# A change to a kernel

A Trainium2 kernel in raw Bass. Each change is traced through the code before it is run; then its result is given, and at the end why.

## The inputs

From the reference program:

~~~python
kernel_name = 'mk_flamingo_gated_d1_seqx_r2_1c6727'
~~~

The reference program's inputs, by name, type and shape:

~~~text
x: float32 [4, 1024, 512]
ctx_1024: float32 [4, 64, 512]
g_xattn: float32 [1]
g_ffn: float32 [1]
L0_xattn_w_q: float32 [512, 1024]
L0_xattn_w_k: float32 [512, 1024]
L0_xattn_w_v: float32 [512, 1024]
L0_xattn_w_o: float32 [1024, 512]
L0_ffn_w_gate: float32 [1536, 512]
L0_ffn_w_up: float32 [1536, 512]
L0_ffn_w_down: float32 [512, 1536]
~~~

## The kernel

This version passes the check below. Parts that the changes do not touch are left out, as marked.

~~~python
from contextlib import ExitStack
import concourse.bass as bass
# ... lines 3 to 9 stand in the diff
ACT = mybir.ActivationFunctionType
X = mybir.AxisListType.X
RMAX = bass.bass_isa.ReduceOp.max
P = 128
B, S, H = 4, 1024, 512
CK = 64
HEADS, HD = 16, 64
INNER = HEADS * HD
I = 1536
TOK = B * S
KT = H // P
PAIRS = HEADS // 2
IT = I // P
QT = TOK // P
BQ = S // P
FT = TOK // 512
# ... lines 26 to 32 left out
LEAD = {}
def at(sem, base, n):
    assert n + LEAD[sem.name] >= 1, (sem.name, n)
    return sem, base + (n + LEAD[sem.name])
def head_starts(pool, sems):
    for s in sems:
        if LEAD[s.name]:
            pool.sem_inc(s, LEAD[s.name])
def flamingo_block(nc, x, ctx, g_xattn, g_ffn, w_q, w_k, w_v, w_o, w_gate, w_up, w_down, out):
    xf = x.rearrange("b s d -> (b s) d")
    cf = ctx.rearrange("b s d -> (b s) d")
    of = out.rearrange("b s d -> (b s) d")
    wsc = [[nc.dram_tensor(f"w{n}_{part}", (P, IT * 512), F32).ap() for part in ("hi", "lo")]
           for n in ("gate", "up", "down")]
    x1_d = nc.dram_tensor("x1_d", (TOK, H), F32).ap()
    xn_d = nc.dram_tensor("xn_d", (TOK, H), F32).ap()
    x_d = [nc.dram_tensor(f"xs{part}_d", (FT, P, KT * 512), F32).ap() for part in ("h", "l")]
    gate_d = nc.dram_tensor("gate_d", (QT, P, IT * P), F32).ap()
    up_d = nc.dram_tensor("up_d", (QT, P, IT * P), F32).ap()
    w_src = [w_gate.rearrange("(r c p) k -> r c p k", r=ROUNDS, p=P),
             w_up.rearrange("(r c p) k -> r c p k", r=ROUNDS, p=P),
             w_down.rearrange("(r p) (c k) -> r c p k", p=P, c=3)]
    with ExitStack() as top:
        phase_sems = []
        def sb(scope, name, shape, dt):
            return scope.enter_context(nc.sbuf_tensor(name, shape, dt))
        def pb(scope, name, n=512):
            return scope.enter_context(nc.psum_tensor(name, [P, n], F32))
        def sem(name, lead=0):
            s = nc.alloc_semaphore(name=name)
# ... lines 63 to 71 stand in the diff
            nc.all_engine_barrier()
            phase_sems.clear()
        mk = (nc, sb, pb, sem, phase_sems)
        ident = sb(top, "ident", [P, P], F32)
        mask = sb(top, "mask", [P, CK], F32)
        half = sb(top, "half", [P, 2], F32)
        sc = sb(top, "sc", [P, 32], F32)
        xmx = sb(top, "xmx", [P, QT], F32)
        umx = sb(top, "umx", [P, FT * IT], F32)
        fmx = sb(top, "fmx", [P, 8], F32)
        pmx = sb(top, "pmx", [P, 16], F32)
        sci = sb(top, "sci", [P, 2], I16)
        scu = sb(top, "scu", [P, 2], U16)
        (TG_X, TG_F, RAW_X, RAW_F, S_X, INV_X, S_G, INV_G, S_U, INV_U, C_F, S_F2, S_O, C_O, C_OUT,
# ... lines 86 to 91 stand in the diff
                wo = sb(early, "wo", [P, PAIRS, H], F32)
                kT = sb(early, "kT", [P, PAIRS, B * CK], F32)
                vT = sb(early, "vT", [P, PAIRS, B * CK], F32)
            W = [sb(ff, f"W{part}", [P, IT, 512], F32R) for part in ("h", "l")]
# ... lines 96 to 101 left out
            x_pair = [[sb(ff, f"xp{part}{n}", [P, KT, 512], F32R) for part in ("h", "l")] for n in range(2)]
            load_w = [lambda eng, c, d=d, s=s: load_weights(eng, W, d, s, c) for d, s in zip(wsc, w_in)]
            with ExitStack() as rows:
                with ExitStack() as early:
                    kbd = sb(early, "kbd", [P, PAIRS, P], F32)
                    vb = sb(early, "vb", [P, PAIRS, CK], F32)
                xr = [sb(rows, f"xr{n}", [P, 4, H], F32) for n in range(2)]
                with ExitStack() as early:
# ... lines 110 to 124 stand in the diff
    return xn_d[bass.ds(T * 512, 512), :].rearrange("(q p) d -> p q d", p=P)
def turn_rows(pe, banks, rows, ident, kt):
    for q in range(4):
        mm = pe.transpose(banks[kt][:, q * P:(q + 1) * P], rows[:, q, kt * P:(kt + 1) * P], ident[:, :])
    return mm
def load_weights(eng, W, d, w_in, c):
    for part, src in zip(W, d):
# ... lines 132 to 138 stand in the diff
        self.q = [sb(ph, f"{tag}q{n}", [P, 512], I16) for n in range(NJ)]
        self.d = [sb(ph, f"{tag}d{n}", [P, 512], F32) for n in range(NJ)]
        self.hi = [sb(ph, f"{tag}hi{n}", [P, 512], F32R) for n in range(NJ)]
        self.lo = [sb(ph, f"{tag}lo{n}", [P, 512], F32R) for n in range(NJ)]
        self.mx = sb(ph, f"{tag}mx", [P, NJ, NBLK], F32)
        self.s = sb(ph, f"{tag}s", [P, NJ, NBLK], F32)
# ... lines 145 to 151 stand in the diff
        self.deq_done, self.turned, self.lo_done = sem(f"{tag}_deq", NJ), sem(f"{tag}_turned", NJ), sem(f"{tag}_lo", NJ)
def blocks(ap):
    return ap.rearrange("p (b k) -> p b k", k=BLK)
def spread(ap):
    return ap.unsqueeze(2).to_broadcast([P, NBLK, BLK])
def job_load(sp, J, i, q, src):
    sp.wait_ge(*at(J.deq_done, J.R * i, q - J.NJ + 1))
    sp.sem_inc(J.apart, 1)
    sp.dma_start(J.w[q % J.NJ][:, :], src).then_inc(J.loaded[q % J.NJ], 16)
def job_scale(dve, J, i, q):
    n = q % J.NJ
    dve.wait_ge(*at(J.loaded[n], 16 * (J.R // J.NJ) * i, 16 * (q // J.NJ + 1)))
    dve.tensor_reduce(J.mx[:, n, :], blocks(J.w[n][:, :]), X, ALU.max, apply_absolute_value=True).then_inc(J.max_done, 1)
    dve.wait_ge(*at(J.max_done, J.R * i, q + 1))
    dve.tensor_scalar(J.s[:, n, :], J.mx[:, n, :], 1.0 / 7.0, TINY, ALU.mult, ALU.max).then_inc(J.scale_done, 1)
    dve.wait_ge(*at(J.scale_done, J.R * i, q + 1))
    dve.reciprocal(J.inv[:, n, :], J.s[:, n, :]).then_inc(J.inv_done, 1)
def job_divide(pool, J, i, q):
    n = q % J.NJ
    pool.wait_ge(*at(J.inv_done, J.R * i, q + 1))
    pool.tensor_tensor(blocks(J.w[n][:, :]), blocks(J.w[n][:, :]), spread(J.inv[:, n, :]), ALU.mult).then_inc(J.div_done, 1)
def job_integer(dve, J, i, q):
    n = q % J.NJ
    dve.wait_ge(*at(J.div_done, J.R * i, q + 1))
    dve.tensor_scalar(J.q[n][:, :], J.w[n][:, :], 1.0, None, ALU.mult).then_inc(J.int_done, 1)
    dve.wait_ge(*at(J.int_done, J.R * i, q + 1))
    dve.wait_ge(*at(J.turned, J.R * i, q - J.NJ + 1))
    dve.tensor_tensor(blocks(J.d[n][:, :]), blocks(J.q[n][:, :]), spread(J.s[:, n, :]), ALU.mult).then_inc(J.deq_done, 1)
def job_turn(pe, J, i, q, ident):
    n, m = q % J.NJ, q % len(J.bank)
    pe.wait_ge(*at(J.lo_done, J.R * i, q - len(J.bank) + 1))
    pe.wait_ge(*at(J.deq_done, J.R * i, q + 1))
    for kt in range(4):
        mm = pe.transpose(J.bank[m][:, kt * P:(kt + 1) * P], J.d[n][:, kt * P:(kt + 1) * P], ident[:, :])
    mm.then_inc(J.turned, 1)
def job_hi(act, J, i, q):
    n, m = q % J.NJ, q % len(J.bank)
    act.wait_ge(*at(J.stored[n], 32 * (J.R // J.NJ) * i, 32 * (q // J.NJ)))
    act.wait_ge(*at(J.turned, J.R * i, q + 1))
    act.activation(J.hi[n][:, :], J.bank[m][:, :], ACT.Copy).then_inc(J.hi_done, 1)
def job_lo(dve, J, i, q):
    n, m = q % J.NJ, q % len(J.bank)
    dve.wait_ge(*at(J.stored[n], 32 * (J.R // J.NJ) * i, 32 * (q // J.NJ)))
    dve.wait_ge(*at(J.hi_done, J.R * i, q + 1))
    dve.tensor_tensor(J.lo[n][:, :], J.bank[m][:, :], J.hi[n][:, :].bitcast(F32), ALU.subtract).then_inc(J.lo_done, 1)
def job_store(sp, J, i, q, dsts):
    n = q % J.NJ
    sp.wait_ge(*at(J.lo_done, J.R * i, q + 1))
    for part, dst in zip((J.hi[n], J.lo[n]), dsts):
# ... lines 201 to 203 left out
        sp.dma_start(dst, src).then_inc(J.stored[n], 16)
def by_input(w, r, c):
    return [d[:, bass.ds(r * (3 * 512) + c * 512, 512)] for d in w]
def diagonal(act, t, bd, b, done):
    for a in range(2):
        rows = slice(a * 64, a * 64 + 64)
# ... lines 210 to 216 stand in the diff
    wqT, wo, kT, vT, kbd, vb, wk, wv, Ah, Al = shared
    TG_X, TG_F, RAW_X, RAW_F, S_X, INV_X, T0, T1 = cols
    with ExitStack() as ph:
# ... lines 220 to 235 left out
        ssum = sb(ph, "ssum", [P, 2, HEADS], F32)
        srec = sb(ph, "srec", [P, 2, HEADS], F32)
        pT = pb(ph, "pT", 1024)
# ... lines 239 to 245 stand in the diff
            cT = sb(early, "cT", [P, KT, B * CK], F32)
        Vh = sb(ph, "Vh", [P, PAIRS, H], F32R)
        Vl = sb(ph, "Vl", [P, PAIRS, H], F32R)
        pw = [pS[0][:, 0:512], pS[0][:, 512:1024]]
        pk, pv = pS[1][:, 0:512], pS[1][:, 512:1024]
# ... lines 251 to 259 left out
               o_ps x1 stats2 mean2 eps2 rstd2 x2 x2max""".split())
        pT_ps, pTh_done, pTl_done = (sem(n, 16) for n in ("pT_ps", "pTh", "pTl"))
        kbd_set, vb_set = sem("kbd_set"), sem("vb_set")
# ... lines 263 to 270 stand in the diff
        def schedule(eng, step, straight=False):
            for k in range(-2, 3):
                step(0, k, lambda j: j >= 0, False)
# ... lines 274 to 309 left out
        def _(sp):
# ... lines 311 to 315 left out
            sp.dma_start(cx[:, :, :], cf.rearrange("(t p) d -> p t d", p=P)).then_inc(ctx_in, 16)
# ... lines 317 to 330 left out
            def step(b, k, have, jobs):
                j = k - 3
                if have(j):
                    n = j % 2
                    sp.wait_ge(*tile(x1_done, b, j))
                    sp.dma_start(x1_d[bass.ds(S * b + j * P, P), :], x1[n][:, :]).then_inc(x1_out[n], 16)
                    if have(j + BQ):
                        sp.dma_start(xin[j % BQ][:, :], xf[bass.ds(S * b + (j + BQ) * P, P), :]).then_inc(x_in[j % BQ], 16)
                    sp.wait_ge(*tile(x2_done, b, j))
                    sp.dma_start(xn_d[bass.ds(S * b + j * P, P), :], x2[n][:, :]).then_inc(x2_out[n], 16)
                if not jobs and b == B - 1:
                    if k == 3:
                        sp.wait_ge(ch_ps, NCH * B)
                        for n in range(2):
                            sp.wait_ge(*at(J.stored[n], 0, 32 * 12 // J.NJ))
                            sp.wait_ge(*at(x2_out[n], 0, 16 * BQ // 2))
                    if 3 <= k < 7:
                        load_gate(sp, k - 3)
                    if 7 <= k < 9:
                        sp.dma_start(xr[k - 7][:, :, :], four_tiles(xn_d, k - 7)).then_inc(xr_in[k - 7], 16)
                q = job_at(k, jobs, 2)
                if q is not None:
                    job_store(sp, J, b, q, job_dst(b, q))
                q = job_at(k, jobs, 1)
                if q is not None:
# ... lines 356 to 364 stand in the diff
            pool.memset(ident[:, :], 0.0).then_inc(const_set, 1)
            pool.memset(mask[:, :], 0.0).then_inc(const_set, 1)
            pool.memset(half[:, 0:1], -0.5).then_inc(const_set, 1)
            pool.memset(half[:, 1:2], LN_EPS).then_inc(const_set, 1)
            pool.wait_ge(const_set, 4)
            pool.affine_select(out=ident[:, :], in_=ident[:, :], compare_op=ALU.not_equal, fill=1.0,
# ... lines 371 to 377 stand in the diff
                pool.wait_ge(*tile(mean_s, b, j))
                pool.wait_ge(*tile(used, b, j - 2))
                pool.tensor_tensor(rs_[:, n, 0:1], mv_[:, n, 1:2], half[:, 1:2], ALU.add).then_inc(eps_s, 1)
                pool.wait_ge(*at(eps_s, 2 * BQ * b, 2 * j + 1))
                pool.tensor_tensor(rs_[:, n, 1:2], rs_[:, n, 0:1], half[:, 0:1], ALU.pow).then_inc(eps_s, 1)
                pool.wait_ge(*at(eps_s, 2 * BQ * b, 2 * j + 2))
                pool.sem_inc(apart_p, 1)
                pool.tensor_scalar(rs_[:, n, 2:3], mv_[:, n, 0:1], rs_[:, n, 1:2], -1.0, ALU.mult, ALU.mult).then_inc(rstd_s, 1)
            def step(b, k, have, jobs):
# ... lines 387 to 390 left out
                if have(k - 1):
# ... lines 392 to 394 left out
                    pool.tensor_tensor(p3, p3, srec[:, j % 2, :].unsqueeze(2).to_broadcast([P, HEADS, CK]),
                                       ALU.mult).then_inc(prob_done, 1)
# ... lines 397 to 401 left out
        def _(act):
            act.dma_start(RAW_X, g_xattn.unsqueeze(0).to_broadcast([P, 1])).then_inc(g_in, 16)
            act.dma_start(RAW_F, g_ffn.unsqueeze(0).to_broadcast([P, 1])).then_inc(g_in, 16)
            def normal(b, j, to, src, mv_, rs_, done):
                n = j % 2
                act.activation(to[n][:, :], src[:, :], ACT.Identity, bias=rs_[:, n, 2:3], scale=rs_[:, n, 1:2]).then_inc(done, 1)
# ... lines 408 to 485 left out
        def _(dve):
            def chunk_low(b, k, ahead, which, n):
                dve.wait_ge(*at(ch_hi, NCH * b, NCH * ahead + 8 * which + n + 1))
                bank = bank_of(k, which, n)
# ... lines 490 to 635 left out
        def _(pe):
            def keys(b, ahead, n):
# ... lines 638 to 640 left out
                for q in range(4):
                    pair = (n % 2) * 4 + q
# ... lines 643 to 753 left out
            for r in range(ROUNDS):
# ... lines 755 to 758 left out
                for a in range(2):
                    for kt in range(KT):
                        mm = pe.transpose(pw[a][:, kt * P:(kt + 1) * P],
                                          wq[:, kt, (2 * r + a) * P:(2 * r + a + 1) * P], ident[:, :])
                    mm.then_inc(wqT_ps, 1)
            for r in range(ROUNDS):
                project(wv, r, wv_in, [(k_sb, 3 + r)] if r < 2 else [(v_sb, r - 1)], v_ps)
            schedule(pe, step)
            pe.wait_ge(*at(sub_done, 0, QT))
# ... lines 768 to 778 stand in the diff
        xh, xl = ([pair[part] for pair in x_pair] for part in range(2))
        xq = [sb(ph, f"gxq{n}", [P, KT, 512], I16) for n in range(2)]
        gmx = sb(ph, "gmx", [P, 2, FT * IT], F32)
        NS = 4
        stage = [sb(ph, f"gst{n}", [P, 512], F32) for n in range(NS)]
        JR = 6
        NJ = 3
        J = Jobs(mk, ph, "gj", JR, NJ, [pb(ph, "gjbank")])
        pG = [pb(ph, f"gpG{n}") for n in range(3)]
        x_out = [sem(f"g_x_out{n}", 32) for n in range(2)]
        st_out = [sem(f"g_st_out{n}", 16) for n in range(NS)]
        xq_done, xh_done, g_ps, g_neg = (sem(f"g_{n}") for n in ("xq", "xh", "ps", "neg"))
# ... lines 791 to 797 stand in the diff
            q = q % JR
            if isinstance(r, int):
                return w_src[1 + q // 3][r, q % 3, :, :]
            return w_src[1 + q // 3][bass.ds(r, 1), q % 3, :, :].rearrange("a p k -> (a p) k")
        def job_dst(i, q):
            if q < 3:
                return by_input(wsc[1], i, q)
            return [d.rearrange("p (i h) -> p i h", h=H)[:, 4 * (q - 3):4 * (q - 3) + 4, bass.ds(i * P, P)] for d in wsc[2]]
        def turned(i, T, kt):
            return at(xT_ps, 2 * KT * i, KT * (T - 1) + kt + 1)
        def traffic(sp, i, last=False):
            for t in range(2):
# ... lines 810 to 814 left out
                for it in range(IT):
# ... lines 816 to 819 left out
                    sp.dma_start(dst.rearrange("a p k -> (a p) k"), stage[n][:, :]).then_inc(st_out[n], 16)
                    if last and t == 1 and it in (2, 5, 8):
                        c = it // 3
                        for n in range(NJ):
                            sp.wait_ge(*at(J.stored[n], 0, 32 * (2 * c + 1)))
                        load_w[1](sp, c)
                    if it == 6 and not last:
                        src = four_tiles(xn_d, (2 * i + (t + 3)) % FT)
                        sp.wait_ge(*turned(i, t + 1, KT - 1))
                        sp.dma_start(xr[(t + 1) % 2][:, :, :], src).then_inc(xr_in[(t + 1) % 2], 16)
                    if it in (2, 6, 10) and not (last and 3 * t + it // 4 + 2 >= JR):
                        q = 3 * t + it // 4
                        job_load(sp, J, i, q + 2, job_src(i, q + 2))
                    if it in (5, 9, 11):
                        q = 3 * t + (5, 9, 11).index(it)
# ... lines 835 to 853 stand in the diff
            def integer(i, T, kt):
                n = T % 2
                if T:
                    act.wait_ge(*turned(i, T, kt))
                    act.wait_ge(*at(xl_done, 2 * KT * i, KT * (T - 2) + kt + 1))
                act.activation(xq[n][:, kt, :], pX[kt][:, :], ACT.Copy, scale=INV_X).then_inc(xq_done, 1)
            def high(i, T, kt):
                act.wait_ge(*at(xq_done, 2 * KT * i, KT * T + kt + 1))
# ... lines 862 to 868 stand in the diff
                    for it in range(IT):
                        m = IT * t + it
                        n = m % NS
                        act.wait_ge(*at(g_ps, 2 * IT * i, m + 1))
                        act.wait_ge(*at(st_out[n], 32 * IT // NS * i, 16 * (m // NS)))
                        act.wait_ge(*at(g_pos, 2 * IT * i, m - NS + 1))
                        act.activation(stage[n][:, :], pG[m % 3][:, :], ACT.Copy, scale=S_X).then_inc(g_sb, 1)
# ... lines 876 to 882 left out
            with act.Fori(0, FT // 2 - 1) as i:
                evictions(i)
            evictions(FT // 2 - 1, last=True)
        @block.vector
        def _(dve):
            def low(i, T, kt):
# ... lines 889 to 894 stand in the diff
                for t in range(2):
                    for it in range(IT):
                        m = IT * t + it
                        dve.wait_ge(*at(g_sb, 2 * IT * i, m + 1))
                        dve.tensor_reduce(gmx[:, 1, bass.ds(2 * IT * i + m, 1)], stage[m % NS][:, :], X, ALU.min).then_inc(g_neg, 1)
                        dve.tensor_reduce(gmx[:, 0, bass.ds(2 * IT * i + m, 1)], stage[m % NS][:, :], X, ALU.max).then_inc(g_pos, 1)
# ... lines 901 to 912 left out
            dve.wait_ge(*at(g_pos, 0, FT * IT))
            dve.wait_ge(g_neg, FT * IT)
            dve.tensor_reduce(GPOS, gmx[:, 0, :], X, ALU.max).then_inc(red, 1)
            dve.tensor_reduce(GNEG, gmx[:, 1, :], X, ALU.min, negate=True).then_inc(red, 1)
            dve.wait_ge(red, 2)
        @block.gpsimd
        def _(pool):
            head_starts(pool, sems)
# ... lines 921 to 924 left out
        def _(pe):
            def transposes(i, T):
                n = T % 2
                pe.wait_ge(*at(xr_in[n], 16 * i, 16 * (T // 2 + 1)))
                for kt in range(KT):
                    pe.wait_ge(*at(xq_done, 2 * KT * i, KT * (T - 1) + kt + 1))
                    turn_rows(pe, pX, xr[n], ident, kt).then_inc(xT_ps, 1)
            def gates(i, last=False):
                for t in range(2):
                    for it in range(IT):
                        m = IT * t + it
                        if it % 3 == 0:
                            pe.wait_ge(w_in[it // 3], 32)
# ... lines 938 to 942 left out
                        product(pe, pG[m % 3], Wh, Wl, xh[t], xl[t], it, ready).then_inc(g_ps, 1)
                        if it == 3 and not (last and t):
# ... lines 945 to 956 stand in the diff
            ready(kt)
        for Ws, xs in ((Wh, xh), (Wh, xl), (Wl, xh)):
            mm = pe.matmul(ps[:, :], Ws[:, it, kt * P:(kt + 1) * P], xs[:, kt, :],
                           start=(kt == 0 and Ws is Wh and xs is xh), stop=(kt == KT - 1 and Ws is Wl))
# ... lines 961 to 971 stand in the diff
    T0, T1, T2, T3, T4 = tmp
    with ExitStack() as ph:
        Wh, Wl = W
        NS = 3
# ... lines 976 to 982 stand in the diff
        ORDER = [FT - 2, FT - 1, *range(FT - 2)]
        HT = FT // 2
        g_in = [sem(f"u_g_in{n}") for n in range(NG)]
        st_out = [sem(f"u_st_out{n}") for n in range(NS)]
        xp_in = [sem(f"u_xp_in{n}", 16 * 2 * KT) for n in range(2)]
        u_ps, u_sb, u_max = sem("u_ps"), sem("u_sb", NU), sem("u_max")
        n_done, sig_done, m_done, pm_done, f_done = (sem(f"u_{n}") for n in ("n", "sig", "m", "pm", "f"))
        link_s, red, spread_s, pos_sig, pos_n, pos_m, fmx_set, apart_v, apart_p = (sem(f"u_{n}") for n in
# ... lines 991 to 994 left out
        def slot_of(k):
            return k * IT * HT // QT if k < QT else SPREAD_AT + 1 + (k - QT) * TAIL // QT
        slot = {(m // IT, m % IT): [k for k in range(2 * QT) if slot_of(k) == m] for m in range(FT * IT)}
        def m_by_pool(k):
            return k >= QT and k % 4 == 3
        due = {(m // IT, m % IT): [k for k in range(2 * QT) if slot_of(k) == m - 1 - m_by_pool(k)] for m in range(FT * IT)}
        def freed(eng, k):
            by = m_by_pool(k)
# ... lines 1003 to 1011 stand in the diff
                    n = m % NS
                    sp.wait_ge(*at(u_sb, 0, m + 1))
                    sp.dma_start(up_d[4 * T + it // 3, :, (it % 3) * 512:(it % 3 + 1) * 512], stage[n][:, :]).then_inc(st_out[n], 16)
                    if it < KT and 1 <= j < FT - 1:
                        for part, src in zip(x_pair[(j + 1) % 2], x_d):
                            sp.dma_start(part[:, it, :].bitcast(F32),
                                         src[ORDER[j + 1], :, it * 512:(it + 1) * 512]).then_inc(xp_in[(j + 1) % 2], 16)
                    for k in due[j, it]:
                        if k + NG < QT:
                            freed(sp, k)
                            sp.dma_start(gb[k % NG][:, :], gate_d[k + NG, :, :]).then_inc(g_in[k % NG], 16)
                    if j == FT - 1 and it in (2, 5, 8):
                        load_w[2](sp, it // 3)
                    if j == FT - 1 and it in (0, 4):
                        part = it // 4
                        for n in range(NS):
# ... lines 1028 to 1039 stand in the diff
                pool.tensor_scalar(nq[:, k, :], gb[k % NG][:, :], INV_G, 0.0, ALU.mult, ALU.add).then_inc(n_done, 1)
            for k in range(QT, 2 * QT):
                if m_by_pool(k):
                    pool.wait_ge(sig_done, k + 1)
                    pool.wait_ge(f_done, k - NM + 1)
                    pool.sem_inc(apart_p, 1)
                    pool.tensor_scalar(mb[k % NM][:, :], gb[k % NG][:, :], SIG_ONE, 0.0, ALU.mult, ALU.add).then_inc(pm_done, 1)
        @block.scalar
        def _(act):
            def sigmoid(k):
# ... lines 1050 to 1053 left out
                act.activation(gb[k % NG][:, :], nq[:, k % QT, :], ACT.Sigmoid, scale=S_G).then_inc(sig_done, 1)
            act.wait_ge(pos_n, 1)
            act.activation(T3, sci[:, 0:1], ACT.Sigmoid, scale=S_G).then_inc(pos_sig, 1)
            for j in range(FT):
                for it in range(IT):
# ... lines 1059 to 1061 left out
                    if m >= NS:
                        act.wait_ge(st_out[n], 16 * (m // NS))
                        act.wait_ge(u_max, m - NS + 1)
                    act.activation(stage[n][:, :], pU[m % NU][:, :], ACT.Copy, scale=S_X).then_inc(u_sb, 1)
# ... lines 1066 to 1068 left out
        def _(dve):
            seq = [0]
            def link(ins):
                seq[0] += 1
                ins.then_inc(link_s, 1)
                dve.wait_ge(link_s, seq[0])
# ... lines 1075 to 1087 left out
            def gated(k):
                freed(dve, k)
                dve.scalar_tensor_tensor(out=nq[:, k - QT, :], in0=nq[:, k - QT, :], scalar=C_F, in1=mb[k % NM][:, :],
                                         op0=ALU.mult, op1=ALU.mult).then_inc(f_done, 1)
            def scale_of_f():
                dve.wait_ge(spread_s, 2)
# ... lines 1094 to 1104 left out
            dve.wait_ge(spread_s, 1)
# ... lines 1106 to 1109 left out
            dve.memset(fmx[:, 0:NG], 0.0).then_inc(fmx_set, 1)
            dve.wait_ge(fmx_set, 1)
            dve.tensor_scalar(sci[:, 0:1], GMAX, INV_G, None, ALU.mult).then_inc(pos_n, 1)
            dve.wait_ge(pos_sig, 1)
            dve.tensor_scalar(scu[:, 0:1], T3, SIG_ONE, None, ALU.mult).then_inc(pos_m, 1)
            for j in range(FT):
                for it in range(IT):
                    m = IT * j + it
                    if (j, it) == (HT, 0):
                        dve.wait_ge(f_done, QT)
                        dve.tensor_reduce(T0, fmx[:, 0:NG], X, ALU.max).then_inc(red, 1)
# ... lines 1121 to 1124 left out
                    dve.wait_ge(*at(u_sb, 0, m + 1))
                    dve.tensor_reduce(umx[:, m:m + 1], stage[m % NS][:, :], X, ALU.max,
                                      apply_absolute_value=True).then_inc(u_max, 1)
# ... lines 1128 to 1134 stand in the diff
            dve.wait_ge(spread_s, 3)
            link(dve.tensor_reduce(T1, pR[:, 0:P], X, ALU.max))
            link(dve.tensor_scalar(S_U, T1, 1.0 / QMAX, TINY, ALU.mult, ALU.max))
            link(dve.reciprocal(INV_U, S_U))
        @block.tensor
        def _(pe):
            def ups(i, t):
                if not isinstance(i, int) or i:
                    pe.wait_ge(*at(xp_in[t], 16 * 2 * KT * i, 0))
                for it in range(IT):
                    if it % 3 == 0:
                        pe.wait_ge(w_in[it // 3], 32)
                    m = IT * t + it
                    pe.wait_ge(*at(u_sb, 2 * IT * i, m - NU + 1))
                    product(pe, pU[m % NU], Wh, Wl, x_pair[t][0], x_pair[t][1], it, None).then_inc(u_ps, 1)
# ... lines 1150 to 1158 stand in the diff
            for t in range(2):
                ups(FT // 4, t)
            for t in range(2):
# ... lines 1162 to 1168 stand in the diff
    with ExitStack() as dn:
        Wh, Wl = W
        flat = [[part[:, :, :].rearrange("p k n -> p (k n)") for part in pair] for pair in x_pair]
        ub = [sb(dn, f"dub{n}", [P, I], F32) for n in range(2)]
        ui = [sb(dn, f"dui{n}", [P, I], I16) for n in range(2)]
        u_in = [sem(f"d_u_in{n}") for n in range(2)]
        ui_done = sem("d_ui")
        def load_up(sp, g):
            sp.dma_start(ub[g % 2][:, :], up_d[g, :, :]).then_inc(u_in[g % 2], 16)
        def integers(act, g):
            act.wait_ge(u_in[g % 2], 16 * (g // 2 + 1))
            act.activation(ui[g % 2][:, :], ub[g % 2][:, :], ACT.Copy, scale=INV_U).then_inc(ui_done, 1)
        with ExitStack() as ph:
# ... lines 1182 to 1188 stand in the diff
            xr = [flat[n][0].bitcast(F32)[:, I:I + H] for n in range(2)]
            NB, NI, NF = len(xub), len(xui), len(fa)
# ... lines 1191 to 1197 stand in the diff
            y_done = sem("d_y", 8)
            block = ph.enter_context(nc.Block())
            def signed(k):
                return k == 0 or k % 3 == 2
            def upto(k, of):
                return len([q for q in range(k + 1) if of(q)])
# ... lines 1204 to 1208 left out
            def _(pool):
                head_starts(pool, [y_done])
            @block.sync
            def _(sp):
                def load_x(g):
                    if g >= 2:
                        sp.wait_ge(*at(y_done, 0, g - 1))
                    sp.dma_start(xr[g % 2], x1_d[g * P:(g + 1) * P, :]).then_inc(x_in[g % 2], 16)
                def output(g):
                    sp.wait_ge(*at(y_done, 0, g + 1))
                    sp.dma_start(of[g * P:(g + 1) * P, :], yo[g % 2]).then_inc(y_out[g % 2], 16)
# ... lines 1220 to 1225 stand in the diff
                for g in range(2):
                    sp.wait_ge(xui_done, [k for k in range(QT) if k % NB == 4 + g][-1] + 1)
                    load_up(sp, g)
                load_w(sp, 3)
# ... lines 1230 to 1241 left out
                for n in range(2):
                    sp.wait_ge(y_out[n], 16 * QT // 2)
# ... lines 1244 to 1246 left out
            def _(act):
# ... lines 1248 to 1253 left out
                for k, g in enumerate(ORDER):
                    act.wait_ge(xu_in[k % NB], 16 * (k // NB + 1))
                    if k >= NI:
# ... lines 1257 to 1265 stand in the diff
                high(0)
                high(1)
                for g in range(2, QT):
# ... lines 1269 to 1272 left out
            def _(dve):
                seq = [0]
                def link(ins):
                    seq[0] += 1
                    ins.then_inc(link_s, 1)
                    dve.wait_ge(link_s, seq[0])
                def largest(out, f, u, scale, column, done):
                    dve.sem_inc(apart, 1)
                    dve.tensor_tensor_reduce(out=out, in0=f, in1=u, scale=scale, scalar=column, op0=ALU.mult, op1=ALU.max,
# ... lines 1282 to 1292 stand in the diff
                        largest(dump, nq[:, g, :], u, -1.0, pmx[:, 2:3], half_done)
                        dve.wait_ge(half_done, upto(k, signed))
                        largest(dump, nq[:, g, :], u, 1.0, pmx[:, n:n + 1], p_done)
                    else:
                        dve.wait_ge(fa_done, k + 1 - upto(k, signed))
                        largest(dump, dump, u, 1.0, pmx[:, n:n + 1], p_done)
                dve.wait_ge(p_done, QT)
                dve.wait_ge(half_done, upto(QT - 1, signed))
                dve.tensor_reduce(T0, pmx[:, 0:3], X, ALU.max).then_inc(red, 1)
                link(dve.tensor_tensor(T2, S_F2, S_U, ALU.mult))
                dve.wait_ge(spread_s, 1)
# ... lines 1304 to 1309 left out
                def finish(g):
# ... lines 1311 to 1315 left out
                    dve.scalar_tensor_tensor(out=yo[n], in0=pD[4 * (g // 4 % 2) + g % 4][:, :], scalar=C_OUT, in1=xr[n],
                                             op0=ALU.mult, op1=ALU.add).then_inc(y_done, 1)
                def quantize(g, which=range(4)):
# ... lines 1319 to 1322 left out
                    for a, (lo, hi) in enumerate(pieces(g)):
                        if a not in which:
                            continue
                        dve.scalar_tensor_tensor(out=oq[n][:, lo:hi], in0=nq[:, g, lo:hi], scalar=C_O,
                                                 in1=ui[n][:, lo:hi], op0=ALU.mult, op1=ALU.mult).then_inc(o_done, 1)
# ... lines 1328 to 1350 left out
            def _(pe):
                def matmuls(t, c, a, qs):
                    n, it = c % 2, 3 * c + a
                    for q in qs:
                        cs = slice(a * 512 + q * P, a * 512 + (q + 1) * P)
                        for os_, Ws in ((oh, Wh), (oh, Wl), (ol, Wh)):
                            mm = pe.matmul(pD[4 * t + q][:, :], os_[n][:, cs], Ws[:, it, :],
# ... lines 1358 to 1368 stand in the diff
                        for c in range(4):
                            pe.wait_ge(w_in[c], 32)
                            if c < 3:
# ... lines 1372 to 1401 left out
~~~

## The check

Each version is built for the chip and then run in the instruction-level simulator with its race detector on. The run must end, and the outputs must be finite and agree with the reference within bounds. A version can fail by a data race, a semaphore race, a deadlock, NaN or inf, wrong values, a read of memory that it has not written, or a refusal by the build. The simulator fills memory that was never written with NaN and refuses most reads of bytes that still belong to an earlier tile.

## Change 1, to the kernel above

~~~diff
--- before.py
+++ after.py
@@ -3,7 +3,6 @@
 from concourse import mybir
 F32 = mybir.dt.float32
 F32R = mybir.dt.float32r
-F16 = mybir.dt.float16
 I16 = mybir.dt.int16
 U16 = mybir.dt.uint16
 ALU = mybir.AluOpType
@@ -63,9 +62,9 @@
             LEAD[s.name] = lead
             phase_sems.append(s)
             return s
-        def lasting(name):
+        def lasting(name, lead=0):
             s = nc.alloc_semaphore(name=name)
-            LEAD[s.name] = 0
+            LEAD[s.name] = lead
             return s
         def release_sems():
             nc.clear_and_free_semaphores(phase_sems)
@@ -86,6 +85,10 @@
          T0, T1, T2, T3, T4, AMAX, GPOS, GNEG, AP2, AN2) = [sc[:, n:n + 1] for n in range(25)]
         w_in = [[lasting(f"w_{n}_in{c}") for c in range(4)] for n in ("gate", "up", "down")]
         xr_in = [lasting(f"g_xr_in{n}") for n in range(2)]
+        x1_out = [lasting(f"x1_out{n}", 16) for n in range(2)]
+        x2_out = [lasting(f"x2_out{n}", 16) for n in range(2)]
+        gate_stored = [lasting(f"pj_stored{n}", 32) for n in range(2)]
+        front_out = (x1_out, x2_out, gate_stored)
         with ExitStack() as ff:
             with ExitStack() as early:
                 wqT = sb(early, "wqT", [P, PAIRS, H], F32)
@@ -110,15 +113,16 @@
                     pS = [pb(early, f"pS{n}", 1024) for n in range(2)]
                 pX = [pb(rows, f"gpX{n}") for n in range(KT)]
                 front_phase(mk, xf, cf, (w_q, w_k, w_v, w_o), (wqT, wo, kT, vT, kbd, vb, wk, wv, Ah, Al), g_xattn, g_ffn, w_src[0], wsc[0],
-                            load_w[0], xr, xr_in, pS, pX, x1_d, xn_d, ident, mask, half, xmx,
+                            load_w[0], xr, xr_in, front_out, pS, pX, x1_d, xn_d, ident, mask, half, xmx,
                             (TG_X, TG_F, RAW_X, RAW_F, S_X, INV_X, T0, T1))
                 release_sems()
-                gate_phase(mk, xn_d, xr, xr_in, pX, x_d, x_pair, gate_d, wsc, w_src, W, w_in[0], load_w, ident, S_X, INV_X, GPOS, GNEG)
+                gate_out = gate_phase(mk, xn_d, xr, xr_in, front_out, pX, x_d, x_pair, gate_d, wsc, w_src, W, w_in[0], load_w, ident, S_X, INV_X, GPOS, GNEG)
             first_u = [sem(f"x_u_in{n}") for n in range(2)]
             nq = sb(ff, "nq", [P, QT, I], I16)
-            up_phase(mk, x_d, x_pair, first_u, gate_d, up_d, W, w_in[1], load_w, ident, nq, umx, fmx, sci, scu, S_X,
+            last_m = sb(ff, "last_m", [P, I], U16)
+            up_out = up_phase(mk, x_d, x_pair, first_u, gate_out, last_m, gate_d, up_d, W, w_in[1], load_w, ident, nq, umx, fmx, sci, scu, S_X,
                      (GPOS, GNEG, sc[:, 23:25], AMAX, S_G, INV_G, S_F2, C_F, S_U, INV_U), (T0, T1, T2, T3, T4))
-            down_phase(mk, x_pair, first_u, up_d, x1_d, of, W, w_in[2], load_w[2], ident, nq, pmx,
+            down_phase(mk, x_pair, first_u, up_out, last_m, up_d, x1_d, of, W, w_in[2], load_w[2], ident, nq, pmx,
                        (S_F2, S_U, INV_U, S_O, C_O, C_OUT, TG_F), (T0, T1, T2, T3))
 ROUNDS = 4
 def four_tiles(xn_d, T):
@@ -132,7 +136,7 @@
         eng.dma_start(part[:, 3 * c:3 * c + 3, :].bitcast(F32),
                       src.rearrange("p (i k) -> p i k", k=512)[:, 3 * c:3 * c + 3, :]).then_inc(w_in[c], 16)
 class Jobs:
-    def __init__(self, mk, ph, tag, R, NJ, bank):
+    def __init__(self, mk, ph, tag, R, NJ, bank, stored=None):
         nc, sb, pb, sem, _ = mk
         self.R, self.NJ = R, NJ
         self.w = [sb(ph, f"{tag}w{n}", [P, 512], F32) for n in range(NJ)]
@@ -145,7 +149,7 @@
         self.inv = sb(ph, f"{tag}inv", [P, NJ, NBLK], F32)
         self.bank = bank
         self.loaded = [sem(f"{tag}_loaded{n}") for n in range(NJ)]
-        self.stored = [sem(f"{tag}_stored{n}", 32) for n in range(NJ)]
+        self.stored = stored or [sem(f"{tag}_stored{n}", 32) for n in range(NJ)]
         self.max_done, self.scale_done, self.inv_done, self.div_done, self.int_done, self.hi_done = (
             sem(f"{tag}_{n}") for n in ("max", "scale", "inv", "div", "int", "hi"))
         self.apart = sem(f"{tag}_apart")
@@ -210,7 +214,7 @@
         act.activation(bd[rows, :, a * 64:a * 64 + 64], t[rows, :, bass.ds(CK * b, CK)], ACT.Copy).then_inc(done, 1)
 def of_batch(act, t, tb, b, done):
     act.activation(tb[:, :, :], t[:, :, bass.ds(CK * b, CK)], ACT.Copy).then_inc(done, 1)
-def front_phase(mk, xf, cf, weights, shared, g_xattn, g_ffn, w_src, w_dst, load_gate, xr, xr_in, pS, pG, x1_d, xn_d, ident, mask, half,
+def front_phase(mk, xf, cf, weights, shared, g_xattn, g_ffn, w_src, w_dst, load_gate, xr, xr_in, front_out, pS, pG, x1_d, xn_d, ident, mask, half,
                 xmx, cols):
     nc, sb, pb, sem, sems = mk
     w_q, w_k, w_v, w_o = weights
@@ -239,7 +243,8 @@
         pX = pb(ph, "pX")
         pO = pb(ph, "pO")
         JB = 4
-        J = Jobs(mk, ph, "pj", JB, 2, [pX])
+        x1_out, x2_out, gate_stored = front_out
+        J = Jobs(mk, ph, "pj", JB, 2, [pX], gate_stored)
         with ExitStack() as early:
             wq = sb(early, "wq", [P, KT, INNER], F32)
             cx = sb(early, "cx", [P, 2, H], F32)
@@ -263,8 +268,6 @@
         apart_p, apart_e = sem("apart_p"), sem("apart_e")
         masked, apart, sx_red, sx_spread, sx_scale = (sem(n) for n in ("masked", "apart", "sx_red", "sx_spread", "sx_scale"))
         ch_ps, ch_hi, ch_lo = sem("ch_ps"), sem("ch_hi"), sem("ch_lo", 2)
-        x1_out = [sem(f"x1_out{n}", 16) for n in range(2)]
-        x2_out = [sem(f"x2_out{n}", 16) for n in range(2)]
         block = ph.enter_context(nc.Block())
         NCH = 16
         HC = INNER // 2
@@ -356,9 +359,6 @@
                     job_load(sp, J, b, q + J.NJ, job_src(b, q + J.NJ))
             schedule(sp, step)
             for n in range(2):
-                sp.wait_ge(*at(x1_out[n], 0, 16 * QT // 2))
-                sp.wait_ge(*at(x2_out[n], 0, 16 * QT // 2))
-                sp.wait_ge(*at(J.stored[n], 0, 32 * 12 // J.NJ))
                 sp.wait_ge(*at(J.loaded[n], 0, 16 * (12 // J.NJ + 1)))
         @block.gpsimd
         def _(pool):
@@ -371,7 +371,7 @@
                                base=0, pattern=[[-1, P]], channel_multiplier=1).then_inc(id_set, 1)
             pool.affine_select(out=mask[:, :], in_=mask[:, :], compare_op=ALU.is_ge, fill=-10000.0,
                                base=0, pattern=[[-1, CK]], channel_multiplier=1).then_inc(id_set, 1)
-            head_starts(pool, sems)
+            head_starts(pool, sems + x1_out + x2_out + gate_stored)
             pool.memset(kbd[:, :, :], 0.0).then_inc(bd_zero, 1)
             def rstd(b, j, mv_, rs_, mean_s, eps_s, rstd_s, used):
                 n = j % 2
@@ -768,11 +768,9 @@
             pe.wait_ge(xr_in[0], 16)
             for kt in range(KT):
                 turn_rows(pe, pG, xr[0], ident, kt)
-            keep_warm(pe, pT[:, 0:512], ident, 12)
             pe.wait_ge(sx_red, 1)
             everywhere(pe, pX[:, 0:P], T0, ident).then_inc(sx_spread, 1)
-            keep_warm(pe, pT[:, 0:512], ident, 3)
-def gate_phase(mk, xn_d, xr, xr_in, pX, x_d, x_pair, gate_d, wsc, w_src, W, w_in, load_w, ident, S_X, INV_X, GPOS, GNEG):
+def gate_phase(mk, xn_d, xr, xr_in, front_out, pX, x_d, x_pair, gate_d, wsc, w_src, W, w_in, load_w, ident, S_X, INV_X, GPOS, GNEG):
     nc, sb, pb, sem, sems = mk
     with ExitStack() as ph:
         Wh, Wl = W
@@ -791,7 +789,7 @@
         xT_ps = sem("g_xT_ps", KT)
         xl_done = sem("g_xl", KT)
         g_sb, g_pos = sem("g_sb", 4), sem("g_pos", NS)
-        red = sem("g_red")
+        red, xq_first = sem("g_red"), sem("g_xq_first")
         block = ph.enter_context(nc.Block())
         def job_src(i, q):
             r = i + q // JR
@@ -835,19 +833,19 @@
                         job_store(sp, J, i, q, job_dst(i, q))
         @block.sync
         def _(sp):
+            for pair, count in zip(front_out, (16 * QT // 2, 16 * QT // 2, 32 * 12 // 2)):
+                for out_ in pair:
+                    sp.wait_ge(*at(out_, 0, count))
             for q in range(2):
                 job_load(sp, J, 0, q, job_src(0, q))
             sp.dma_start(xr[0][:, :, :], four_tiles(xn_d, 2)).then_inc(xr_in[0], 16)
             with sp.Fori(0, FT // 2 - 1) as i:
                 traffic(sp, i)
             traffic(sp, FT // 2 - 1, last=True)
-            for n in range(NS):
-                sp.wait_ge(*at(st_out[n], 0, 16 * FT * IT // NS))
             for n in range(2):
                 sp.wait_ge(*at(x_out[n], 0, 32 * (FT // 2 - 1)))
                 sp.wait_ge(*at(xr_in[n], 0, 16 * (FT // 2 + (n == 0))))
             for n in range(NJ):
-                sp.wait_ge(*at(J.stored[n], 0, 32 * JR * ROUNDS // NJ))
                 sp.wait_ge(*at(J.loaded[n], 0, 16 * (JR * ROUNDS // NJ)))
         @block.scalar
         def _(act):
@@ -862,7 +860,11 @@
                 act.wait_ge(*at(x_out[T % 2], 32 * i, 32 * (T // 2)))
                 act.activation(xh[T % 2][:, kt, :], xq[T % 2][:, kt, :], ACT.Copy).then_inc(xh_done, 1)
             for kt in range(KT):
-                integer(0, 0, kt)
+                if kt % 2 == 0:
+                    integer(0, 0, kt)
+                else:
+                    act.wait_ge(xq_first, kt // 2 + 1)
+                    act.sem_inc(xq_done, 1)
                 high(0, 0, kt)
             def evictions(i, last=False):
                 for t in range(2):
@@ -889,6 +891,9 @@
                 n = T % 2
                 dve.wait_ge(*at(xh_done, 2 * KT * i, KT * T + kt + 1))
                 dve.tensor_tensor(xl[n][:, kt, :], xq[n][:, kt, :], xh[n][:, kt, :].bitcast(F32), ALU.subtract).then_inc(xl_done, 1)
+            for kt in (1, 3):
+                dve.tensor_scalar(xq[0][:, kt, :], pX[kt][:, :], INV_X, None, ALU.mult).then_inc(xq_first, 1)
+            dve.wait_ge(xq_first, 2)
             for kt in range(KT):
                 low(0, 0, kt)
             def extremes(i, last=False):
@@ -945,12 +950,10 @@
                             transposes(i, t + 1)
                         if it % 4 == 3:
                             job_turn(pe, J, i, 3 * t + it // 4, ident)
-            keep_warm(pe, pG[2][:, :], ident, 7)
             with pe.Fori(0, FT // 2 - 1) as i:
                 gates(i)
             gates(FT // 2 - 1, last=True)
-            pe.wait_ge(*at(xq_done, 0, KT * FT))
-            keep_warm(pe, pX[0][:, :], ident, 12)
+    return (st_out, 16 * FT * IT // NS), (J.stored, 32 * JR * ROUNDS // NJ)
 def product(pe, ps, Wh, Wl, xh, xl, it, ready):
     for kt in range(KT):
         if ready:
@@ -961,11 +964,7 @@
     return mm
 def everywhere(pe, ps, column, ident):
     return pe.transpose(ps, column.to_broadcast([P, P]), ident[:, :])
-def keep_warm(pe, ps, ident, n):
-    words = ident[:, :].bitcast(F16)
-    for _ in range(n):
-        pe.matmul(ps, words[:, 0:P], words.unsqueeze(1).to_broadcast([P, 2, 2 * P]), start=True, stop=True)
-def up_phase(mk, x_d, x_pair, first_u, gate_d, up_d, W, w_in, load_w, ident, nq, umx, fmx, sci, scu, S_X, cols, tmp):
+def up_phase(mk, x_d, x_pair, first_u, gate_out, last_m, gate_d, up_d, W, w_in, load_w, ident, nq, umx, fmx, sci, scu, S_X, cols, tmp):
     nc, sb, pb, sem, sems = mk
     GPOS, GNEG, A2, AMAX, S_G, INV_G, S_F2, C_F, S_U, INV_U = cols
     GMAX = A2[:, 0:1]
@@ -976,7 +975,8 @@
         stage = [sb(ph, f"ust{n}", [P, 512], F32) for n in range(NS)]
         NG, NM = 3, 2
         gb = [sb(ph, f"gb{n}", [P, I], F32) for n in range(NG)]
-        mb = [sb(ph, f"mb{n}", [P, I], U16) for n in range(NM)]
+        mb = [sb(ph, "mb0", [P, I], U16), last_m]
+        (gate_spilled, spills), (weights_stored, stores) = gate_out
         NU = 6
         pU = [pb(ph, f"pU{n}") for n in range(NU)]
         pR = pb(ph, "upR")
@@ -1003,9 +1003,17 @@
             eng.wait_ge(pm_done if by else m_done, len([q for q in range(k + 1) if m_by_pool(q) == by]))
         @block.sync
         def _(sp):
+            for s in gate_spilled:
+                sp.wait_ge(*at(s, 0, 16 * IT * 2 // len(gate_spilled)))
             for n in range(NG):
                 sp.dma_start(gb[n][:, :], gate_d[n, :, :]).then_inc(g_in[n], 16)
+            for s in weights_stored:
+                sp.wait_ge(*at(s, 0, stores - 32))
             load_w[1](sp, 3)
+            for s in gate_spilled:
+                sp.wait_ge(*at(s, 0, spills))
+            for s in weights_stored:
+                sp.wait_ge(*at(s, 0, stores))
             for j, T in enumerate(ORDER):
                 for it in range(IT):
                     m = IT * j + it
@@ -1028,12 +1036,13 @@
                             sp.wait_ge(st_out[n], 16 * (IT // NS))
                         sp.dma_start(x_pair[0][part][:, :, :].bitcast(F32).rearrange("p k n -> p (k n)")[:, 0:I],
                                      up_d[4 * ORDER[0] + part, :, :]).then_inc(first_u[part], 16)
-            for n in range(NS):
-                sp.wait_ge(st_out[n], 16 * FT * IT // NS)
         @block.gpsimd
         def _(pool):
-            head_starts(pool, sems)
+            head_starts(pool, xp_in)
             pool.wait_ge(link_s, 4)
+            for pair, count in gate_out:
+                for s in pair:
+                    pool.wait_ge(*at(s, 0, count))
             for k in range(QT):
                 pool.wait_ge(g_in[k % NG], 16 * (k // NG + 1))
                 pool.sem_inc(apart_p, 1)
@@ -1128,7 +1137,7 @@
                     for k in due[j, it]:
                         if k < QT:
                             lowest(k)
-                        else:
+                        elif k < 2 * QT - 1:
                             gated(k)
             dve.wait_ge(u_max, FT * IT)
             dve.tensor_reduce(T0, umx[:, :], X, ALU.max).then_inc(red, 1)
@@ -1150,9 +1159,9 @@
                     if isinstance(i, int) and IT * (2 * i + t) + it == SPREAD_AT:
                         pe.wait_ge(red, 1)
                         everywhere(pe, pR[:, 0:P], T0, ident).then_inc(spread_s, 1)
+            head_starts(pe, [u_sb])
             everywhere(pe, pR[:, 0:P], GPOS, ident)
             everywhere(pe, pR[:, P:2 * P], GNEG, ident).then_inc(spread_s, 1)
-            keep_warm(pe, pU[5][:, :], ident, 3)
             with pe.Fori(0, FT // 4) as i:
                 for t in range(2):
                     ups(i, t)
@@ -1162,7 +1171,13 @@
                 ups(FT // 4 + 1, t)
             pe.wait_ge(red, 2)
             everywhere(pe, pR[:, 0:P], T0, ident).then_inc(spread_s, 1)
-def down_phase(mk, x_pair, first_u, up_d, x1_d, of, W, w_in, load_w, ident, nq, pmx, cols, tmp):
+    def last_gated(dve, done):
+        k = 2 * QT - 1
+        freed(dve, k)
+        dve.scalar_tensor_tensor(out=nq[:, QT - 1, :], in0=nq[:, QT - 1, :], scalar=C_F, in1=last_m[:, :],
+                                 op0=ALU.mult, op1=ALU.mult).then_inc(done, 1)
+    return last_gated, (st_out, 16 * FT * IT // NS)
+def down_phase(mk, x_pair, first_u, up_out, last_m, up_d, x1_d, of, W, w_in, load_w, ident, nq, pmx, cols, tmp):
     nc, sb, pb, sem, sems = mk
     S_F2, S_U, INV_U, S_O, C_O, C_OUT, TG_F = cols
     T0, T1, T2, T3 = tmp
@@ -1182,7 +1197,8 @@
             ORDER = [*range(QT - 8, QT), *range(QT - 8)]
             xub = [*(flat[n][part].bitcast(F32)[:, 0:I] for n in range(2) for part in range(2)), ub[0][:, :], ub[1][:, :]]
             xui = [ui[0], ui[1], *(sb(ph, f"xui{n}", [P, I], I16) for n in range(2, 4))]
-            fa = [sb(ph, f"xfa{n}", [P, I], I16) for n in range(2)]
+            fa = [sb(ph, "xfa0", [P, I], I16)[:, :], last_m[:, :].bitcast(I16)]
+            last_gated, (up_spilled, spills) = up_out
             oq = fa
             yo = [xui[2 + n].bitcast(F32)[:, 0:H] for n in range(2)]
             oh, ol = ([flat[n][part][:, 0:I] for n in range(2)] for part in range(2))
@@ -1191,7 +1207,7 @@
             pD = [pb(ph, f"pD{n}") for n in range(8)]
             xu_in = [*first_u, *(sem(f"x_u_in{n}") for n in range(2, NB))]
             xui_done, fa_done, p_done, half_done = (sem(f"x_{n}") for n in ("ui", "fa", "p", "half"))
-            pmx_set, apart, link_s, red, spread_s = (sem(f"x_{n}") for n in ("pmx_set", "apart", "link", "red", "spread"))
+            last_f, pmx_set, apart, link_s, red, spread_s = (sem(f"x_{n}") for n in ("last_f", "pmx_set", "apart", "link", "red", "spread"))
             x_in = [sem(f"d_x_in{n}") for n in range(2)]
             y_out = [sem(f"d_y_out{n}") for n in range(2)]
             o_done, oh_done, ol_done, d_ps = (sem(f"d_{n}") for n in ("o", "oh", "ol", "ps"))
@@ -1220,6 +1236,9 @@
                 for k, g in enumerate(ORDER):
                     if k < 2:
                         continue
+                    if k == 4:
+                        for s in up_spilled:
+                            sp.wait_ge(s, spills)
                     if k >= NB:
                         sp.wait_ge(xui_done, k - NB + 1)
                     sp.dma_start(xub[k % NB], up_d[g, :, :]).then_inc(xu_in[k % NB], 16)
@@ -1257,9 +1276,11 @@
                         act.wait_ge(p_done, k - NI + 1)
                     act.activation(xui[k % NI][:, :], xub[k % NB], ACT.Copy if signed(k) else ACT.Abs, scale=INV_U).then_inc(xui_done, 1)
                     if not signed(k):
+                        if k == 1:
+                            act.wait_ge(last_f, 1)
                         if k >= NF:
                             act.wait_ge(p_done, k - NF + 1)
-                        act.activation(fa[k % NF][:, :], nq[:, g, :], ACT.Abs).then_inc(fa_done, 1)
+                        act.activation(fa[k % NF], nq[:, g, :], ACT.Abs).then_inc(fa_done, 1)
                 for g in range(2):
                     act.wait_ge(p_done, [k for k in range(QT) if k % NI == g][-1] + 1)
                     integers(act, g)
@@ -1282,11 +1303,13 @@
                                              accum_out=column).then_inc(done, 1)
                 dve.memset(pmx[:, :], 0.0).then_inc(pmx_set, 1)
                 dve.wait_ge(pmx_set, 1)
+                last_gated(dve, last_f)
+                dve.wait_ge(last_f, 1)
                 for k, g in enumerate(ORDER):
                     dve.wait_ge(xui_done, k + 1)
                     if k >= 2:
                         dve.wait_ge(p_done, k - 1)
-                    dump, u, n = fa[k % NF][:, :], xui[k % NI][:, :], k % 2
+                    dump, u, n = fa[k % NF], xui[k % NI][:, :], k % 2
                     if signed(k):
                         if upto(k, signed) >= 2:
                             dve.wait_ge(half_done, upto(k, signed) - 1)
@@ -1358,11 +1381,8 @@
                                            start=(it == 0 and os_ is oh and Ws is Wh),
                                            stop=(it == IT - 1 and os_ is ol))
                     return mm
-                pe.wait_ge(p_done, QT - 3)
-                keep_warm(pe, pD[6][:, :], ident, 20)
                 pe.wait_ge(red, 1)
                 everywhere(pe, pD[7][:, 0:P], T0, ident).then_inc(spread_s, 1)
-                keep_warm(pe, pD[6][:, :], ident, 8)
                 with pe.Fori(0, FT // 2) as i:
                     for t in range(2):
                         pe.wait_ge(*at(y_done, 8 * i, 4 * t - 4))
~~~

### Trace

1. Hunks in order.
- The F16 import and `keep_warm` go, with every printed call.
- `lasting` gains a lead. `x1_out`, `x2_out` (lead 16) and `pj_stored` (lead 32) become lasting and travel in `front_out`.
- A new tensor `last_m` [P,1536] U16 is allocated after `nq`. It serves as `mb[1]` in up and `fa[1]` in down.
- `Jobs` takes `stored`. Front sp drops three end waits and gate sp gains them at its start.
- The front head starts cover the lasting semaphores.
- Gate: DVE converts `kt` 1 and 3 into `xq[0]`, with `xq_first`. Gate sp drops its `st_out` and `stored` end waits.
- Up: sp and pool wait for gate's stores. Head starts narrow to `xp_in` (pool) and `u_sb` (pe). The last `gated` (k=63) moves to down as `last_gated`, and the `st_out` end wait moves to down at k==4.
- Down: `last_f`, `fa` as APs, and warmers removed.

2. Lasting semaphore counts. QT=32, so each `x1_out[n]` gets 16 stores of 16 = 256, plus lead 16 = 272. Gate waits `at(out_,0,256)` = 272. `gate_stored`: 12 jobs over 2 slots = 6 × 32 = 192, plus 32 = 224, and `32*12//2` gives 192+32. Are the heads given once? `head_starts(pool, sems + x1_out + x2_out + gate_stored)` adds them in front. They are not in `phase_sems`, so neither gate's `head_starts(pool, sems)` nor the clear in `release_sems` touches them.

3. Up head starts. `phase_sems` is not cleared after gate, so the old `head_starts(pool, sems)` would add a second lead to gate's `st_out` and `stored`, now waited on in up. The new call names only `xp_in`. The leads printed for up are on `xp_in` (128) and `u_sb` (6), the latter given by `head_starts(pe, [u_sb])`. PE then waits for m=0 at value 1 and for m=6 at 7. ACT raises `u_sb` only after `u_ps`, which follows on PE, so sp's wait for 7 means m=0 is done. For `xp_in[0]`, the first DMA is issued at j=1, behind `u_sb` from products that PE began after seeing 128. Counts close.

4. DVE share of the first tile. DVE writes `xq[0][:,1]` and `[:,3]` from `pX[1]` and `pX[3]`. Who fills pX? Front's closing `turn_rows`, which ends without an increment; ACT's unchanged `integer(0,0,kt)` also reads pX without a wait, in a version that passes, so the block end covers compute completion. ACT reads banks 0 and 2 while DVE reads 1 and 3, so no bank is shared. ACT for kt=1 waits `xq_first` 1, then `sem_inc(xq_done, 1)` gives 2. It had waited for `xq_done` ≥ 1 in `high(0,0,0)`, so an earlier activation cannot be overtaken. kt=2 gives 3; kt=3 waits `xq_first` 2 and gives 4. PE's next transposes into pX[1] wait `xq_done` ≥ 2, hence after DVE's read. DVE itself waits `xq_first` 2 before `low`. DVE may read PSUM with one tensor input, and the int16 output is in SBUF, so the operands are legal. DVE conversion to I16 is already used in `job_integer`.

5. Front to gate, stores in flight. The last stores of `x1[n]` and `x2[n]` (j=7, k=10) may still read front's SBUF when gate starts. Only gate's sp waits for them. ACT and DVE write `xq[0]` at once, then the first four `stage` tiles and their `gmx` columns, needing only `w_in` from front. Those lie within the 8 KiB + 768 B + 8 KiB at the start of gate's `ph`. Do `x1` and `x2` lie there? Their allocation is in left-out lines 220 to 235, so it cannot be decided. The front `J.hi/lo` stores are harmless: sp in front waits for all of them at k==3 of the tail. Gate's J buffers are reached only through loads issued behind sp's new waits. `xin` alone takes 16 KiB of front's `ph`, so `x1`/`x2` may well lie beyond the zone; this stays an open risk.

6. DRAM across front to gate. sp waits `x2_out` before reading `four_tiles(xn_d, 2)`. `x1_d` is read only in down, after sp saw `x1_out`. Ordered.

7. Gate to up, SBUF. Relative to the end of `x_pair`: gate holds xr 16 KiB, xq 8, gmx 0.75, stage 8, and J of roughly 28, ending near 61 KiB. Up holds nq at 0 to 96 KiB, last_m 96 to 99, ust 99 to 105, gb 105 to 123, mb0 123 to 126. Only nq overlaps stage and J.hi/lo. Its first writer is pool's `tensor_scalar(nq...)`, behind `for pair, count in gate_out: ... wait_ge`. That closes it.

8. Gate to up, DRAM. `gb[0..2]` read `gate_d` rows 0 to 2, stored in the first 12 spills (T=0). The wait is 16·12·2/4 = 96 plus lead 16, that is 24 spills. Could a later spill's partial counts fill it? ACT waits `st_out` before reusing a stage, so each semaphore has one store outstanding. Later `gb` loads follow the full wait of 384+16, since 96 spills / 4 × 16 = 384. `load_w[1](sp, 3)` needs the last up-weight store. Per slot there are 8 jobs (256); the seventh is q=n of round 3, the up weight, and `stores - 32` = 224 covers seven. The eighth's `job_hi` waits for the seventh's stores, so no mixing occurs.

9. `last_gated`. k=63: `63 % 4 == 3`, so pool writes `mb[1]` = `last_m`; `freed(dve, 63)` waits `pm_done`. Pool's own wait there is `f_done` ≥ 62, reached by k=32..62 together with the first half's 32 (63 in all). No printed line waits for 64. In down, DVE writes `nq[:,31,:]` and raises `last_f`. ACT's first write to `fa[1]` is k=1 (unsigned), behind `act.wait_ge(last_f, 1)`. Row 31 is `ORDER[7]`, later on both engines. DVE's first dump into `fa[1]` comes after its own `last_f` wait. `last_m[:, :].bitcast(I16)` keeps the 2-byte size, and `oq[n][:, lo:hi]` works on an AP. Pool's read of gb[0] (105 to 111) against the `ub[1]` load rests on the block end, as in step 4. C_F is in `sc`, which lasts.

10. Up to down. `ub` at 99 to 111 KiB overlaps ust; these are `xub[4]` and `[5]`, and `if k == 4` waits for 16·96/3 = 512 on each first. k=2 and 3 read rows 26 and 27 of T=6, the first stored, and sp had waited `16 * (IT // NS)`. Other rows come after the full wait. Before k=4 ACT writes ui and xui at 111 KiB and above, clear of ust.

11. Removed warmers. Their banks (pT, pG[2], pX[0], pU[5], pD[6]) were given scratch values only. The waits on `p_done` and `xq_done` served only them; `red` still gates `everywhere`, and Block ends cover PE. Space is unchanged: one mb and one xfa are replaced by last_m.

12. Weighing. Counts, leads and DRAM orders agree, and each moved wait is placed where the overlap needs it. The riskiest new access that the print does close is pool's write of nq over gate's stages, closed by the `gate_out` wait. What remains is ACT and DVE writing `xq[0]` and `stage` while the last `x1`/`x2` stores fly, with their addresses unprinted; were it to fail, a data race would come first. The forecast is a pass.

Verdict before the run: it passes the check (chance of passing: 72 in 100).

### Result

The version passed the check. It also gave the right result on a Trainium2 chip.

## Why change 1 passed

A near version failed with a semaphore race:

~~~text
SemaphoreRace: SP (I-6913) waits for semaphore $138 g_st_out0 >= 400, which can be met by SP (I-4758) (incremented it to 400) and also by Pool (I-7238) (incremented it to 416): on hardware the wait may pass after either.
~~~

From that version to this one:

~~~diff
--- before.py
+++ after.py
@@ -1039,5 +1039,5 @@
         @block.gpsimd
         def _(pool):
-            head_starts(pool, [s for s in sems if s is not u_sb])
+            head_starts(pool, xp_in)
             pool.wait_ge(link_s, 4)
             for pair, count in gate_out:
~~~

The easiest place to break is the lead on gate's semaphores. `release_sems()` is printed only between front and gate, so in up `sems` is the same `phase_sems` list and still holds `g_st_out*` (lead 16) and gate's `stored` (lead 32). Up now waits on them: `sp.wait_ge(*at(s, 0, spills))` is 16·12·8/4 + 16 = 400.

The near version ran `head_starts(pool, [s for s in sems if s is not u_sb])`, which gives those leads a second time. Its message shows this: SP's increment brings `g_st_out0` to 400, Pool's brings it to 416 = 400 + 16, and nothing orders Pool's after SP's wait or after the increments which that wait counts. The wait could therefore be met with one gate store, worth 16, still missing.

This version's `head_starts(pool, xp_in)` touches only up's own semaphores, and `head_starts(pe, [u_sb])` gives the other printed lead of up. The deciding rule comes from the code and the message: a lead is given before the waits that count it, and on these store semaphores a second one that the wait's value does not count is safe only when it is ordered after such a wait or after the increments that the wait counted.

The SBUF overlap is held by pool's loop over `gate_out` before its first write of `nq`, and the late `up_d` stores by `if k == 4:` ahead of the loads into `ub`.

The trace in hindsight. Step 3 decided it: it names the uncleared `phase_sems` and the second lead, the very fault of the near version. Recounted: 272, 224, 400, 96 + 16, 224 for seven jobs, 63 and 512 all hold. Step 5 rested on left-out lines (the addresses of `x1` and `x2`), and its placing of `xin` in front's `ph` is a guess; the race detector met no conflict there, which settles it for the simulator, while on the chip only a right result was seen. Steps 4, 9 and 11 lean on the Block end waiting for compute engines, which no printed line shows. The `f_done` doubt of step 9 is settled by the run ending.

To carry over. When a semaphore with a head start is carried into a later phase to be waited on there, check that the later phase's head-start list, built from a list not cleared in between, does not increment it again, unless that increment is ordered after the wait or after the increments that the wait counted.
